# A change to a kernel

A Trainium2 kernel in Tile for eight cores. Each change is traced through the code before it is run; then its result is given, and at the end why.

## The inputs

From the reference program:

~~~python
kernel_name = 'mk_prb_d1_jaxref_r4_ee1492'
~~~

The reference program's inputs, by name, type and shape, before any split over the cores:

~~~text
L0_attn_x: bfloat16 [8, 1024, 256]
L0_attn_W1: bfloat16 [256, 1024]
L0_attn_b1: bfloat16 [1024]
L0_attn_W2: bfloat16 [256, 256]
L0_attn_b2: bfloat16 [256]
L0_attn_gamma: bfloat16 [256]
L0_attn_beta: bfloat16 [256]
L0_ffn_ln1_g: bfloat16 [256]
L0_ffn_ln1_b: bfloat16 [256]
L0_ffn_w1: bfloat16 [1024, 256]
L0_ffn_b1: bfloat16 [1024]
L0_ffn_ln2_g: bfloat16 [1024]
L0_ffn_ln2_b: bfloat16 [1024]
L0_ffn_w2: bfloat16 [256, 1024]
L0_ffn_b2: bfloat16 [256]
~~~

## The kernel

This version passes the check below.

~~~python
import concourse.tile as tile
import concourse.bass as bass
from concourse import mybir
from concourse.masks import make_identity
F32 = mybir.dt.float32
BF = mybir.dt.bfloat16
I32 = mybir.dt.int32
ALU = mybir.AluOpType
ACTF = mybir.ActivationFunctionType
AX = mybir.AxisListType
EPS = 1e-5
GROUP = [list(range(8))]
def input_shard_spec():
    return {"L0_attn_x": (("core_a", "core_b", "hbm"), None, None)}
def kernel(tc, ins, outs):
    with tc.manual_schedule(engines={mybir.EngineType.PE, mybir.EngineType.Activation, mybir.EngineType.DVE,
                                    mybir.EngineType.Pool, mybir.EngineType.SP}):
        _kernel(tc, ins, outs)
def _kernel(tc, ins, outs):
    nc = tc.nc
    P = 128
    x_d = ins["L0_attn_x"]
    out_v = outs[0].rearrange("r (p j) d -> p r (j d)", p=P)
    with (
        tc.tile_pool(name="cst", bufs=1) as cst,
        tc.tile_pool(name="wrk", bufs=4) as wrk,
        tc.tile_pool(name="big", bufs=1) as big,
        tc.tile_pool(name="att", bufs=4) as attp,
        tc.tile_pool(name="evr", bufs=2) as evp,
        tc.tile_pool(name="psu", bufs=2, space=bass.MemoryType.PSUM) as psu,
        tc.tile_pool(name="psa", bufs=1, space=bass.MemoryType.PSUM) as psa,
        tc.tile_pool(name="psm", bufs=1, space=bass.MemoryType.PSUM) as psm,
    ):
        def misc(shape, dt=F32):
            return psm.tile(shape, dt, name="misc")
        x_sb = cst.tile([P, 8, 256], BF, name="x_sb")
        xv = x_d[0].rearrange("(p j) d -> p j d", p=P)
        W1_sb = cst.tile([P, 2, 1024], BF, name="W1_sb")
        W1v = ins["L0_attn_W1"].rearrange("(c p) e -> p c e", p=P)
        vo = {}
        off = 0
        for nm in ("L0_attn_gamma", "L0_attn_beta", "L0_ffn_ln1_g",
                   "L0_ffn_ln1_b", "L0_ffn_ln2_g", "L0_ffn_ln2_b", "L0_ffn_b1"):
            vo[nm] = off
            off += ins[nm].shape[0] // P
        vecs = cst.tile([off, P], BF, name="vecs")
        def vload(eng, nm):
            n = ins[nm].shape[0] // P
            eng.dma_start(out=vecs[vo[nm]:vo[nm] + n, :], in_=ins[nm].rearrange("(a b) -> a b", b=P))
        nc.sync.dma_start(out=x_sb[:, 0:2, :], in_=xv[:, 0:2, :])
        nc.scalar.dma_start(out=x_sb[:, 2:4, :], in_=xv[:, 2:4, :])
        nc.sync.dma_start(out=W1_sb[:, :, 512:1024], in_=W1v[:, :, 512:1024])
        b1r = cst.tile([8, P], BF, name="b1r")
        nc.scalar.dma_start(out=b1r[:], in_=ins["L0_attn_b1"].rearrange("(a b) -> a b", b=P))
        bv_pad = cst.tile([P, 256], BF, name="bv_pad")
        nc.vector.memset(bv_pad[:], 0.0)
        ones_bf = cst.tile([P, 512], BF, name="ones_bf")
        nc.vector.memset(ones_bf[:], 1.0)
        nc.sync.dma_start(out=W1_sb[:, :, 256:512], in_=W1v[:, :, 256:512])
        nc.sync.dma_start(out=bv_pad[0:1, :], in_=ins["L0_attn_b1"].rearrange("(a b) -> a b", a=1)[:, 256:512])
        nc.sync.dma_start(out=x_sb[:, 4:8, :], in_=xv[:, 4:8, :])
        for nm in vo:
            vload(nc.sync, nm)
        nc.sync.dma_start(out=W1_sb[:, :, 0:256], in_=W1v[:, :, 0:256])
        w1_sb = cst.tile([P, 8, 256], BF, name="w1_sb")
        nc.sync.dma_start(out=w1_sb[:], in_=ins["L0_ffn_w1"].rearrange("(c p) d -> p c d", p=P))
        w2_sb = cst.tile([P, 2, 1024], BF, name="w2_sb")
        nc.sync.dma_start(out=w2_sb[:], in_=ins["L0_ffn_w2"].rearrange("(c p) h -> p c h", p=P))
        W2_sb = cst.tile([P, 2, 256], BF, name="W2_sb")
        nc.sync.dma_start(out=W2_sb[:], in_=ins["L0_attn_W2"].rearrange("(c p) d -> p c d", p=P))
        b2_bc = cst.tile([P, 2, 256], BF, name="b2_bc")
        for i, nm in enumerate(("L0_attn_b2", "L0_ffn_b2")):
            nc.sync.dma_start(out=b2_bc[:, i, :], in_=ins[nm].rearrange("(a b) -> a b", a=1).to_broadcast([P, 256]))
        dum = cst.tile([P, 1], F32, name="dum")
        epst = cst.tile([P, 1], F32, name="epst")
        nc.vector.memset(epst[:], EPS)
        nc.scalar.activation(dum[:], epst[:], ACTF.Sqrt, scale=1.0)
        pidx = cst.tile([P, 1], I32, name="pidx")
        nc.gpsimd.iota(pidx[:], pattern=[[0, 1]], base=0, channel_multiplier=1)
        mhalf = cst.tile([P, 8], F32, name="mhalf")
        nc.gpsimd.memset(mhalf[:], -0.5)
        ident = cst.tile([P, P], BF, name="ident")
        make_identity(nc, ident[:])
        vpad = cst.tile([P, 8, 2304], BF, name="vpad")
        masks = cst.tile([P, 2], F32, name="masks")
        pbit = cst.tile([P, 1], I32, name="pbit")
        warm = misc([P, 512])
        def warm_up(n):
            for _ in range(n):
                nc.tensor.matmul(warm[:], lhsT=ones_bf[:, 0:P], rhs=ones_bf[:], start=True, stop=True)
        warm_up(7)
        W2c = cst.tile([P, 2, 257], BF, name="W2c")
        W2f = cst.tile([P, 8, 257], BF, name="W2f")
        c256 = cst.tile([P, P], BF, name="c256")
        c1024 = cst.tile([P, P], BF, name="c1024")
        cmean = cst.tile([P, P], F32, name="cmean")
        def vzero(lo, hi):
            nc.gpsimd.memset(vpad[:, lo:hi, :].rearrange("p a b -> p (a b)").bitcast(F32), 0.0)
        def late_consts():
            nc.vector.tensor_scalar(pbit[:], pidx[:], 27, 31, op0=ALU.logical_shift_left, op1=ALU.logical_shift_right)
            nc.vector.tensor_copy(masks[:, 1:2], pbit[:])
            nc.vector.tensor_scalar(masks[:, 0:1], masks[:, 1:2], -1.0, 1.0, op0=ALU.mult, op1=ALU.add)
        late_consts()
        vzero(0, 2)
        vzero(2, 4)
        def later_consts():
            vzero(4, 8)
            nc.gpsimd.memset(c256[:], 1.0 / 256)
            nc.gpsimd.memset(c1024[:], 1.0 / 1024)
            nc.gpsimd.memset(cmean[:], 1.0 / 262144)
            nc.gpsimd.memset(W2c[:, :, 256:257], 1.0)
            nc.gpsimd.memset(W2f[:, :, 256:257], 1.0)
        mv = cst.tile([P, 8, 2], F32, name="mv")
        r1 = cst.tile([P, 8], F32, name="r1")
        r12 = cst.tile([P, 8], F32, name="r12")
        xn = cst.tile([P, 8, 256], BF, name="xn")
        xnT = cst.tile([P, 4, 2, 256], BF, name="xnT")
        b1T = cst.tile([P, 8], F32, name="b1T")
        vT = cst.tile([P, off], F32, name="vT")
        def vcol(nm, i):
            return vT[:, vo[nm] + i: vo[nm] + i + 1]
        def ln_stat(j):
            st = wrk.tile([P, 6], F32, name="bst")
            nc.vector.bn_stats(st[:], x_sb[:, j, :])
            nc.vector.bn_aggr(mv[:, j, :], st[:])
        def ln_r(j0, nj):
            ve = wrk.tile([P, 4], F32, name="ve")
            nc.gpsimd.tensor_scalar(ve[:, 0:nj], mv[:, j0:j0 + nj, 1], EPS, None, op0=ALU.add)
            nc.gpsimd.tensor_tensor(r1[:, j0:j0 + nj], ve[:, 0:nj], mhalf[:, 0:nj], op=ALU.pow)
        def ln_x(j):
            nc.vector.tensor_scalar(xn[:, j, :], x_sb[:, j, :], mv[:, j, 0:1], r1[:, j:j + 1],
                                    op0=ALU.subtract, op1=ALU.mult)
        def ln_r_act(j0, nj):
            sd = wrk.tile([P, 2], F32, name="sd")
            nc.scalar.activation(sd[:], mv[:, j0:j0 + nj, 1], ACTF.Sqrt, bias=epst[:], scale=1.0)
            return sd
        def bn(j):
            st = wrk.tile([P, 6], F32, name="bst")
            nc.vector.bn_stats(st[:], x_sb[:, j, :])
            return st
        def agg(j, st):
            nc.vector.bn_aggr(mv[:, j, :], st[:])
        st0 = bn(0)
        st1 = bn(1)
        agg(0, st0)
        agg(1, st1)
        sd01 = ln_r_act(0, 2)
        nc.scalar.activation(dum[:], epst[:], ACTF.Silu, scale=1.0)
        st2 = bn(2)
        nc.vector.reciprocal(r1[:, 0:2], sd01[:])
        tpb = misc([P, 8], BF)
        nc.tensor.transpose(tpb[:], b1r[:], ident[0:8, 0:8])
        ln_x(0)
        ln_x(1)
        nc.vector.tensor_copy(b1T[:], tpb[:])
        def tp_pair(jj, tp):
            for j in (2 * jj, 2 * jj + 1):
                for c in range(2):
                    o = (2 * c + j % 2) * P
                    nc.tensor.transpose(tp[:, o:o + P], xn[:, j, c * P:(c + 1) * P], ident[:])
        def tp_evac(jj, tp):
            nc.vector.tensor_copy(xnT[:, jj, :, :].rearrange("p c t -> p (c t)"), tp)
        tp0 = psa.tile([P, 1024], BF, name="av")
        tp_pair(0, tp0)
        tp_evac(0, tp0[:, 0:512])
        st3 = bn(3)
        agg(2, st2)
        agg(3, st3)
        ln_r(2, 2)
        later_consts()
        qT = cst.tile([P, 2, 1024], BF, name="qT")
        kT = cst.tile([P, 2, 1024], BF, name="kT")
        km = cst.tile([P, 2, 2, 1024], BF, name="km")
        uT = cst.tile([P, 2, 1024], BF, name="uT")
        PROJ = {"q": (qT, 512), "k": (kT, 768), "u": (uT, 0)}
        def proj_mm(o, nm, c, t0, n):
            base = PROJ[nm][1]
            for kc in range(2):
                rhs = xnT[:, t0 // 256, kc, :] if n == 256 else xnT[:, t0 // 256:t0 // 256 + 2, kc, :]
                nc.tensor.matmul(o[:, 0:n], lhsT=W1_sb[:, kc, base + c * P: base + (c + 1) * P], rhs=rhs,
                                 start=kc == 0, stop=kc == 1)
        def proj_evac(src, nm, c, t0, n):
            dst, base = PROJ[nm]
            nc.scalar.activation(dst[:, c, t0:t0 + n], src, ACTF.Silu, bias=b1T[:, base // P + c:base // P + c + 1], scale=1.0)
            if nm == "k":
                for par in range(2):
                    nc.vector.tensor_scalar(km[:, c, par, t0:t0 + n], kT[:, c, t0:t0 + n],
                                            masks[:, par:par + 1], None, op0=ALU.mult)
        def v_bank(pt, j0):
            for i in range(2):
                o = pt[:, i * 256:(i + 1) * 256]
                for kc in range(2):
                    nc.tensor.matmul(o, lhsT=xnT[:, j0 // 2, kc, i * P:(i + 1) * P], rhs=W1_sb[:, kc, 256:512],
                                     start=kc == 0, stop=False)
                nc.tensor.matmul(o, lhsT=ones_bf[:, 0:P], rhs=bv_pad[:], start=False, stop=True)
        def v_evac(pt, j0):
            src = pt.rearrange("p (b h e) -> p b h e", b=2, e=16)
            dst = vpad[:, j0:j0 + 2, :].rearrange("p j (h f) -> p j h f", f=144)[:, :, :, 0:16]
            nc.scalar.activation(dst, src, ACTF.Silu, scale=1.0)
        def proj_unit(*items):
            st = {}
            def S():
                pt = st["pt"] = psu.tile([P, 3, 512], F32, name="u")
                for bank, it in enumerate(items):
                    if it[0] == "v":
                        v_bank(pt[:, bank, :], it[1])
                    else:
                        proj_mm(pt[:, bank, :], *it)
            def A():
                pt = st["pt"]
                i = 0
                while i < len(items):
                    it = items[i]
                    if it[0] == "v":
                        v_evac(pt[:, i, :], it[1])
                        i += 1
                    else:
                        nm, c, t0, n = it
                        k = i + 1
                        while k < len(items) and items[k][0:3] == (nm, c, t0 + n):
                            n += items[k][3]
                            k += 1
                        proj_evac(pt[:, i:k, :].rearrange("p a b -> p (a b)")[:, 0:n], nm, c, t0, n)
                        i = k
            runs = []
            for it in items:
                if it[0] != "v" and runs and runs[-1][0] != "v" and it[0:3] == (runs[-1][0], runs[-1][1], runs[-1][2] + runs[-1][3]):
                    runs[-1] = runs[-1][0:3] + (runs[-1][3] + it[3],)
                else:
                    runs.append(it)
            return dict(S=S, A=A, V=None, att=False,
                        s=110 + sum(790 if it[0] == "v" else it[3] * 1.03 for it in items),
                        a=sum(480 if it[0] == "v" else 145 + it[3] / 1.2 for it in runs))
        s12 = cst.tile([P, 4], F32, name="s12")
        wq1 = cst.tile([P, 2, 1024], BF, name="wq1")
        wq2 = cst.tile([P, 8, 256], BF, name="wq2")
        xc = cst.tile([P, 8, 256], F32, name="xc")
        hT = cst.tile([P, 2, 1024], BF, name="hT")
        gT = cst.tile([P, 8, 1024], BF, name="gT")
        F_sb = cst.tile([P, 8, 258], F32, name="F_sb")
        wt1 = cst.tile([P, 8, 256], BF, name="wt1")
        wt2 = cst.tile([P, 2, 1024], BF, name="wt2")
        wg2 = w1_sb
        wga = cst.tile([P, 2, 256], BF, name="wga")
        cv = cst.tile([P, 256], F32, name="cv")
        ghs = cst.tile([P, 4], F32, name="ghs")
        rs = [cst.tile([P, 4], F32, name="rs%d" % i) for i in range(2)]
        thr = cst.tile([P, 4], F32, name="thr")
        def rowsum(w, i, hh):
            nc.vector.tensor_reduce(rs[i][:, hh:hh + 1], w[:, hh * 512:(hh + 1) * 512], axis=AX.X, op=ALU.add,
                                    apply_absolute_value=True)
        def mean_scale(i):
            pm = misc([P, 4])
            nc.tensor.matmul(pm[:], lhsT=cmean[:], rhs=rs[i][:], start=True, stop=True)
            nc.vector.tensor_reduce(s12[:, i:i + 1], pm[:], axis=AX.X, op=ALU.add)
            nc.vector.tensor_scalar(s12[:, i:i + 1], s12[:, i:i + 1], EPS, None, op0=ALU.max)
            nc.vector.tensor_scalar(thr[:, 2 * i:2 * i + 1], s12[:, i:i + 1], 0.5, None, op0=ALU.mult)
            nc.vector.tensor_scalar(thr[:, 2 * i + 1:2 * i + 2], s12[:, i:i + 1], -0.5, None, op0=ALU.mult)
        def ternary(dst, w, i, hh):
            sl = slice(hh * 512, (hh + 1) * 512)
            neg = wrk.tile([P, 512], BF, name="neg")
            nc.vector.tensor_scalar(neg[:], w[:, sl], thr[:, 2 * i + 1:2 * i + 2], None, op0=ALU.is_lt)
            nc.vector.scalar_tensor_tensor(dst[:, sl], w[:, sl], thr[:, 2 * i:2 * i + 1], neg[:],
                                           op0=ALU.is_gt, op1=ALU.subtract)
        def xn2_tile(j):
            t = wrk.tile([P, 256], BF, name="xn2")
            nc.vector.tensor_scalar(t[:], x_sb[:, j, :], mv[:, j, 0:1], r12[:, j:j + 1],
                                    op0=ALU.subtract, op1=ALU.mult)
            return t
        queue = []
        w1f = w1_sb[:].rearrange("p c d -> p (c d)")
        w2f = w2_sb[:].rearrange("p c h -> p (c h)")
        wt1f = wt1[:].rearrange("p c d -> p (c d)")
        wt2f = wt2[:].rearrange("p c h -> p (c h)")
        xn2 = {}
        bb = big.tile([P, 10, P], BF, name="bb")
        def add(pe, dve, fn, *args):
            queue.append((pe * 0.515 + 130 if pe else 0, dve, fn, args))
        def gap():
            add(0, -1, None)
        late = {"pe": 0.0, "dve": 0.0}
        def step_bg(room, span, before):
            pe = dve = cnt = 0
            while queue:
                p, d, fn, args = queue[0]
                if d < 0:
                    if cnt == 0:
                        queue.pop(0)
                    break
                if p and (cnt or p > room or late["dve"] > before + 200):
                    break
                if cnt and late["dve"] + dve + d > span + 200:
                    break
                if not cnt and not p and late["dve"] > span:
                    break
                queue.pop(0)
                fn(*args)
                pe += p
                dve += d
                cnt += 1
            late["dve"] = max(0.0, late["dve"] + dve - span)
            return pe
        def xnT_half1():
            tp = misc([P, 1024], BF)
            for jj in (2, 3):
                tp_pair(jj, tp[:, (jj - 2) * 512:(jj - 1) * 512])
            for jj in (2, 3):
                tp_evac(jj, tp[:, (jj - 2) * 512:(jj - 1) * 512])
        def vecs_T():
            tpv = misc([P, off], BF)
            nc.tensor.transpose(tpv[:], vecs[:], ident[0:off, 0:off])
            nc.vector.tensor_copy(vT[:], tpv[:])
            for c in range(2):
                nc.gpsimd.tensor_scalar(bb[:, c, :], ones_bf[:, 0:P], vcol("L0_attn_beta", c), None, op0=ALU.mult)
            for hc in range(8):
                nc.gpsimd.tensor_scalar(bb[:, 2 + hc, :], ones_bf[:, 0:P], vcol("L0_ffn_ln2_b", hc), None, op0=ALU.mult)
        def second_norm():
            vv = wrk.tile([P, 8], F32, name="vv")
            nc.gpsimd.tensor_mul(vv[:], r1[:], r1[:])
            nc.gpsimd.tensor_mul(vv[:], vv[:], mv[:, :, 1])
            nc.gpsimd.tensor_scalar(vv[:], vv[:], EPS, None, op0=ALU.add)
            nc.gpsimd.tensor_tensor(vv[:], vv[:], mhalf[:], op=ALU.pow)
            nc.gpsimd.tensor_mul(r12[:], r1[:], vv[:])
        def scale1():
            mean_scale(0)
            for k in range(2):
                nm = ("L0_ffn_ln1_g", "L0_ffn_ln1_b")[k]
                nc.vector.tensor_scalar(ghs[:, 2 * k:2 * k + 2], vT[:, vo[nm]:vo[nm] + 2], s12[:, 0:1], None, op0=ALU.mult)
        def hT_norm(j):
            xn2[j] = xn2_tile(j)
        def hT_make(gidx, c):
            tp = misc([P, 512], BF)
            for jj in range(4):
                nc.tensor.transpose(tp[:, jj * P:(jj + 1) * P], xn2[4 * gidx + jj][:, c * P:(c + 1) * P], ident[:])
            nc.vector.tensor_scalar(hT[:, c, gidx * 512:(gidx + 1) * 512], tp[:],
                                    ghs[:, c:c + 1], ghs[:, 2 + c:3 + c], op0=ALU.mult, op1=ALU.add)
        def wq1_make(c, hh):
            tp = misc([P, 512], BF)
            for i in range(4):
                nc.tensor.transpose(tp[:, i * P:(i + 1) * P], wt1[:, 4 * hh + i, c * P:(c + 1) * P], ident[:])
            nc.vector.tensor_copy(wq1[:, c, hh * 512:(hh + 1) * 512], tp[:])
        def wq2_make(hq):
            tp = misc([P, 2, 256], BF)
            for i in range(2):
                for c in range(2):
                    nc.tensor.transpose(tp[:, i, c * P:(c + 1) * P], wt2[:, c, (2 * hq + i) * P:(2 * hq + i + 1) * P], ident[:])
            nc.vector.tensor_copy(wq2[:, 2 * hq:2 * hq + 2, :], tp[:])
        def wg2_make(h0):
            for hc in range(h0, h0 + 4):
                nc.vector.tensor_scalar(wg2[:, hc, :], wq2[:, hc, :], vcol("L0_ffn_ln2_g", hc), None, op0=ALU.mult)
        def wga_make():
            for c in range(2):
                nc.vector.tensor_scalar(wga[:, c, :], W2_sb[:, c, :], vcol("L0_attn_gamma", c), None, op0=ALU.mult)
            nc.vector.tensor_add(cv[:], b2_bc[:, 0, :], b2_bc[:, 1, :])
        def W2c_make():
            cm = misc([P, 256])
            for c in range(2):
                nc.tensor.matmul(cm[:], lhsT=c256[:], rhs=wga[:, c, :], start=c == 0, stop=c == 1)
            cms = big.tile([P, 256], F32, name="cms")
            nc.vector.tensor_copy(cms[:], cm[:])
            for c in range(2):
                nc.gpsimd.tensor_sub(W2c[:, c, 0:256], wga[:, c, :], cms[:])
        def W2f_make():
            cm = misc([P, 256])
            for hc in range(8):
                nc.tensor.matmul(cm[:], lhsT=c1024[:], rhs=wg2[:, hc, :], start=hc == 0, stop=hc == 7)
            xn2["cms"] = big.tile([P, 256], F32, name="cms2")
            nc.vector.tensor_copy(xn2["cms"][:], cm[:])
        def W2f_sub(h0):
            nc.vector.tensor_sub(W2f[:, h0:h0 + 4, 0:256], wg2[:, h0:h0 + 4, :],
                                 xn2["cms"][:].rearrange("p (a d) -> p a d", a=1).to_broadcast([P, 4, 256]))
        def cv_a():
            pa = misc([P, 256])
            for c in range(2):
                nc.tensor.matmul(pa[:], lhsT=bb[:, c, :], rhs=W2_sb[:, c, :], start=c == 0, stop=c == 1)
            nc.vector.tensor_add(cv[:], cv[:], pa[:])
        def cv_b():
            pa = misc([P, 256])
            for hc in range(8):
                nc.tensor.matmul(pa[:], lhsT=bb[:, 2 + hc, :], rhs=wq2[:, hc, :], start=hc == 0, stop=hc == 7)
            nc.vector.scalar_tensor_tensor(cv[:], pa[:], s12[:, 1:2], cv[:], op0=ALU.mult, op1=ALU.add)
            for j in range(8):
                nc.gpsimd.tensor_add(xc[:, j, :], x_sb[:, j, :], cv[:])
        def stat2(j):
            ln_stat(j)
            ln_stat(j + 1)
            ln_r(j, 2)
        def xnT_q1():
            tp = psa.tile([P, 1024], BF, name="av")
            tp_pair(1, tp)
            tp_evac(1, tp[:, 0:512])
        add(0, 900, stat2, 4)
        add(0, 900, stat2, 6)
        for j in range(4, 8):
            add(0, 256, ln_x, j)
        add(1024, 662, xnT_half1)
        add(0, 1, second_norm)
        for hh in range(4):
            add(0, 602, rowsum, w1f, 0, hh)
        add(40, 106, vecs_T)
        add(512, 800, scale1)
        for hh in range(4):
            add(0, 800, ternary, wt1f, w1f, 0, hh)
        for j in range(4):
            add(0, 256, hT_norm, j)
        for hh in range(2):
            add(512, 331, wq1_make, 0, hh)
        for c in range(2):
            add(512, 452, hT_make, 0, c)
        for j in range(4, 8):
            add(0, 256, hT_norm, j)
        for hh in range(2):
            add(512, 331, wq1_make, 1, hh)
        for c in range(2):
            add(512, 452, hT_make, 1, c)
        for hh in range(4):
            add(0, 602, rowsum, w2f, 1, hh)
        add(512, 600, mean_scale, 1)
        for hh in range(4):
            add(0, 800, ternary, wt2f, w2f, 1, hh)
        add(0, 700, wga_make)
        for hq in range(4):
            add(512, 331, wq2_make, hq)
        add(512, 333, W2c_make)
        add(0, 520, wg2_make, 0)
        add(0, 520, wg2_make, 4)
        add(2048, 333, W2f_make)
        add(0, 1100, W2f_sub, 0)
        add(0, 1100, W2f_sub, 4)
        add(512, 335, cv_a)
        add(2048, 396, cv_b)
        def rsqrt_from(dst, S, Q, n, eps, cnt, lo=0, hi=128):
            m2 = wrk.tile([P, cnt], F32, name="m2%d" % cnt)
            nc.vector.scalar_tensor_tensor(m2[lo:hi], S, 1.0 / (n * n), S, op0=ALU.mult, op1=ALU.mult)
            var = wrk.tile([P, cnt], F32, name="var%d" % cnt)
            nc.vector.scalar_tensor_tensor(var[lo:hi], Q, 1.0 / n, m2[lo:hi], op0=ALU.mult, op1=ALU.subtract)
            nc.gpsimd.tensor_scalar(var[lo:hi], var[lo:hi], 0.0, eps, op0=ALU.max, op1=ALU.add)
            nc.gpsimd.tensor_tensor(dst, var[lo:hi], mhalf[lo:hi, 0:cnt], op=ALU.pow)
        rF = cst.tile([P, 8], F32, name="rF")
        def bg_ffn():
            pf = {}
            def part(j, hh):
                if hh == 0:
                    pf[j] = misc([P, 258])
                    gj = gT[:, :, j * P:(j + 1) * P]
                    pf[j, 1] = attp.tile([P, 8, P], BF, name="gsq", bufs=2)
                    nc.vector.tensor_mul(pf[j, 1][:], gj, gj)
                for hc in range(4 * hh, 4 * hh + 4):
                    nc.tensor.matmul(pf[j][:, 0:257], lhsT=gT[:, hc, j * P:(j + 1) * P], rhs=W2f[:, hc, :],
                                     start=hc == 0, stop=hc == 7)
            def sums(j):
                part(j, 1)
                for hc in range(8):
                    nc.tensor.matmul(pf[j][:, 257:258], lhsT=pf[j, 1][:, hc, :], rhs=ones_bf[:, 0:1],
                                     start=hc == 0, stop=hc == 7)
                nc.vector.tensor_copy(F_sb[:, j, :], pf[j][:])
            def factor(j0):
                sl = slice(j0, j0 + 4)
                rr = wrk.tile([P, 4], F32, name="rr")
                rsqrt_from(rr[:], F_sb[:, sl, 256], F_sb[:, sl, 257], 1024, EPS, 4)
                nc.gpsimd.tensor_mul(rF[:, sl], rr[:], s12[:, 1:2].to_broadcast([P, 4]))
            def fold(j):
                nc.vector.scalar_tensor_tensor(xc[:, j, :], F_sb[:, j, 0:256], rF[:, j:j + 1], xc[:, j, :],
                                               op0=ALU.mult, op1=ALU.add)
            for j in range(8):
                add(1028, 600, part, j, 0)
                add(1400, 333, sums, j)
                if j % 4 == 3:
                    add(0, 300, factor, j - 3)
                if j == 5:
                    for jj in range(4):
                        add(0, 396, fold, jj)
            for jj in range(4, 8):
                add(0, 396, fold, jj)
        zT = cst.tile([P, 2, 1024], BF, name="zT")
        zsq = cst.tile([P, 2, 1024], BF, name="zsq")
        Y_sb = F_sb
        rY = cst.tile([P, 8], F32, name="rY")
        yo = xn
        def y_matmul(py, q0, m, part=None):
            lo = q0 % P
            hi = lo + m
            for c in range(2):
                if part is None or part == c:
                    nc.tensor.matmul(py[lo:hi, 0:257], lhsT=zT[:, c, q0:q0 + m], rhs=W2c[:, c, :], start=c == 0, stop=c == 1)
        def q_matmul(py, q0, m):
            lo = q0 % P
            hi = lo + m
            for c in range(2):
                nc.tensor.matmul(py[lo:hi, 257:258], lhsT=zsq[:, c, q0:q0 + m], rhs=ones_bf[:, 0:1],
                                 start=c == 0, stop=c == 1)
        def bg_out(q0, n):
            m = min(n, P)
            lo = q0 % P
            hi = lo + m
            j0, nj = q0 // P, (n + P - 1) // P
            def ymul(j):
                py = misc([P, 258])
                y_matmul(py, j * P + lo, m)
                q_matmul(py, j * P + lo, m)
                nc.vector.tensor_copy(Y_sb[lo:hi, j, :], py[lo:hi, :])
            def factor():
                sl = slice(j0, j0 + nj)
                rsqrt_from(rY[lo:hi, sl], Y_sb[lo:hi, sl, 256], Y_sb[lo:hi, sl, 257], 256, EPS * 2.0 ** 20, nj, lo=lo, hi=hi)
            def fin(j):
                nc.vector.scalar_tensor_tensor(yo[lo:hi, j, :], Y_sb[lo:hi, j, 0:256], rY[lo:hi, j:j + 1], xc[lo:hi, j, :],
                                               op0=ALU.mult, op1=ALU.add)
            for j in range(j0, j0 + nj):
                add(800, 333, ymul, j)
            add(0, 300, factor)
            gap()
            for j in range(j0, j0 + nj):
                add(0, 396, fin, j)
                if nj == 1 or (j - j0) % 2 == 1:
                    add(0, 0, gather, j - min(1, nj - 1), min(2, nj), lo, hi)
        tail = {}
        def tail_pre(q0, m):
            py = tail["py"] = misc([P, 258])
            y_matmul(py, q0, m, 0)
        def tail_out(q0, m):
            j, lo, hi = q0 // P, q0 % P, q0 % P + m
            py = tail["py"]
            y_matmul(py, q0, m, 1)
            m2 = wrk.tile([P, 1], F32, name="m2t")
            nc.scalar.activation(m2[lo:hi], py[lo:hi, 256:257], ACTF.Square, scale=1.0 / 256)
            q_matmul(py, q0, m)
            var = wrk.tile([P, 1], F32, name="vart")
            nm2 = wrk.tile([P, 1], F32, name="nm2t")
            nc.vector.tensor_scalar(nm2[lo:hi], m2[lo:hi], -1.0, EPS * 2.0 ** 20, op0=ALU.mult, op1=ALU.add)
            nc.vector.scalar_tensor_tensor(var[lo:hi], py[lo:hi, 257:258], 1.0 / 256, m2[lo:hi], op0=ALU.mult, op1=ALU.max)
            sd = wrk.tile([P, 1], F32, name="sdt")
            nc.scalar.activation(sd[lo:hi], var[lo:hi], ACTF.Sqrt, bias=nm2[lo:hi], scale=1.0)
            nc.vector.reciprocal(rY[lo:hi, j:j + 1], sd[lo:hi])
            nc.vector.scalar_tensor_tensor(yo[lo:hi, j, :], py[lo:hi, 0:256], rY[lo:hi, j:j + 1], xc[lo:hi, j, :],
                                           op0=ALU.mult, op1=ALU.add)
            gather(j, 1, lo, hi)
        def gather(j0, nj, lo, hi):
            ev = evp.tile([P, 8, nj * 256], BF, name="ev%d_%d" % (nj, lo), bufs=nj)
            src = yo[lo:hi, j0:j0 + nj, :].rearrange("p j d -> p (j d)")
            with tc.collective(replica_groups=GROUP, shared_outs=[ev[lo:hi]], sems=1) as cc:
                (recv,) = cc.sems
                cc.remote_dma_broadcast_einops(ev[lo:hi], src, remote_sem=recv, repeat="R p f -> S p R f")
                cc.wait_inc(recv, 16, acquire=[ev[lo:hi]])
            nc.sync.dma_start(out=out_v[lo:hi, :, j0 * 256:(j0 + nj) * 256], in_=ev[lo:hi])
        def att_unit(blocks):
            st = {}
            def S():
                ut = st["ut"] = psu.tile([P, 3, 512], F32, name="u")
                for ki in range(max(512 // b["n"] for b in blocks)):
                    for i, b in enumerate(blocks):
                        n = b["n"]
                        if ki >= 512 // n:
                            continue
                        c, g, par = b["c"], b["g"], b["par"]
                        kt = b["kt0"] + ki
                        nc.tensor.matmul(ut[:, i, ki * n:(ki + 1) * n],
                                         lhsT=km[32 * g:32 * g + 32, c, par, kt * P:(kt + 1) * P],
                                         rhs=qT[32 * g:32 * g + 32, c, b["q0"]:b["q0"] + n],
                                         start=True, stop=True)
            def A():
                nb = len(blocks)
                at = st["at"] = attp.tile([P, 3, 512], BF, name="at")
                nc.scalar.activation(at[:, 0:nb, :].rearrange("p a b -> p (a b)"),
                                     st["ut"][:, 0:nb, :].rearrange("p a b -> p (a b)"), ACTF.Silu, scale=1.0)
            def V(part, tiled):
                at = st["at"]
                s0 = blocks[0]["sec"]
                mine = [(i, b) for i, b in enumerate(blocks) if (b["sec"] is s0) == (part == 0)]
                if not mine:
                    return
                sec = mine[0][1]["sec"]
                if sec["av"] is None:
                    sec["av"] = psa.tile([P, 512], F32, name="av")
                    tiled = False
                n = sec["n"]
                nk = 512 // n
                order = [(ki, i, b) for ki in range(nk) for i, b in mine]
                for ki, i, b in order:
                    hh = 2 * b["g"] + b["par"]
                    base = b["c"] * 1152 + hh * P
                    lo, hi = (32 * b["g"], 32 * b["g"] + 32) if tiled and sec["left"] > 1 else (0, P)
                    nc.tensor.matmul(sec["av"][lo:hi, 0:n], lhsT=vpad[:, b["kt0"] + ki, base + lo:base + hi],
                                     rhs=at[:, i, ki * n:(ki + 1) * n],
                                     start=sec["left"] == 64, stop=sec["left"] == 1)
                    sec["left"] -= 1
                if sec["left"] == 0:
                    sec["done"](sec)
            return dict(S=S, A=A, V=V, att=True, s=375, a=51 + 427 * len(blocks), nb=len(blocks), n=blocks[-1]["n"])
        pend = []
        units = []
        def flush():
            if pend:
                units.append(att_unit(list(pend)))
                pend.clear()
        def section(q0, n, c, specials=None, last=False):
            nk = 512 // n
            def done(sec):
                nc.vector.tensor_mul(zT[:, c, q0:q0 + n], sec["av"][:, 0:n], uT[:, c, q0:q0 + n])
                nc.vector.tensor_mul(zsq[:, c, q0:q0 + n], zT[:, c, q0:q0 + n], zT[:, c, q0:q0 + n])
                if c == 1:
                    if last:
                        tail_out(q0, n)
                    else:
                        bg_out(q0, n)
            sec = {"av": None, "left": 64, "done": done, "n": n}
            cnt = 0
            for ktg in range(8 // nk):
                for par in range(2):
                    for g in range(4):
                        if specials and cnt in specials:
                            for sp in specials[cnt]:
                                if sp == "flush":
                                    flush()
                                else:
                                    units.append(sp)
                        pend.append(dict(c=c, g=g, par=par, kt0=ktg * nk, q0=q0, n=n, sec=sec))
                        cnt += 1
                        if len(pend) == 3:
                            flush()
        def gelu_units():
            blks = [(hc, hf) for hf in range(2) for hc in range(8)]
            us = []
            i0 = 0
            for k in range(8):
                pool, nb = ((psu, 3), (psm, 1), (psu, 3), (psa, 1))[k % 4]
                bs = blks[i0:i0 + nb]
                i0 += nb
                def mk(bs, pool):
                    st = {}
                    def S():
                        if pool is psu:
                            st["pt"] = psu.tile([P, 3, 512], F32, name="u")
                        else:
                            st["pt"] = pool.tile([P, 1, 512], F32, name="misc" if pool is psm else "av")
                        for i, (hc, hf) in enumerate(bs):
                            for kc in range(2):
                                nc.tensor.matmul(st["pt"][:, i, :], lhsT=wq1[:, kc, hc * P:(hc + 1) * P],
                                                 rhs=hT[:, kc, hf * 512:(hf + 1) * 512], start=kc == 0, stop=kc == 1)
                    def A():
                        for i, (hc, hf) in enumerate(bs):
                            g = gT[:, hc, hf * 512:(hf + 1) * 512]
                            nc.scalar.activation(g, st["pt"][:, i, :], ACTF.Gelu, bias=vcol("L0_ffn_b1", hc), scale=1.0)
                    return dict(S=S, A=A, V=None, att=False, s=110 + 526 * len(bs), a=571 * len(bs), gelu=True)
                us.append(mk(bs, pool))
            def start_ffn(part, tiled):
                if part == 0:
                    bg_ffn()
            us[-1]["V"] = start_ffn
            return ["flush"] + us
        section(0, 256, 0, {
            6: [proj_unit(("k", 0, 256, 256), ("v", 2))],
            8: ["flush"],
            14: [proj_unit(("k", 0, 512, 512), ("v", 4))],
            16: ["flush"],
            19: [proj_unit(("v", 6), ("u", 0, 0, 512))],
            25: [proj_unit(("q", 0, 256, 512), ("q", 0, 768, 256))],
        })
        section(256, 512, 0, {
            10: [proj_unit(("k", 1, 0, 512), ("k", 1, 512, 512))],
            22: [proj_unit(("q", 1, 0, 512), ("q", 1, 512, 512))],
            34: [proj_unit(("u", 0, 512, 512), ("u", 1, 0, 512))],
            46: [proj_unit(("u", 1, 512, 512))],
        })
        section(0, 256, 1, {0: gelu_units()})
        section(256, 512, 1)
        section(768, 128, 0)
        section(768, 128, 1)
        section(896, 64, 0)
        section(896, 64, 1)
        section(960, 64, 0)
        section(960, 64, 1, last=True)
        flush()
        tpk = psu.tile([P, 3, 512], F32, name="u")
        proj_mm(tpk[:, 0, :], "k", 0, 0, 256)
        tpq = psu.tile([P, 3, 512], F32, name="u")
        proj_mm(tpq[:, 0, :], "q", 0, 0, 256)
        proj_evac(tpk[:, 0, 0:256], "k", 0, 0, 256)
        proj_evac(tpq[:, 0, 0:256], "q", 0, 0, 256)
        for j in range(2, 4):
            ln_x(j)
        vm = misc([P, 512])
        v_bank(vm, 0)
        v_evac(vm[:], 0)
        units[0]["S"]()
        xnT_q1()
        n = len(units)
        for i in range(n):
            u = units[i]
            nxt = units[i + 1] if i + 1 < n else None
            nn = units[i + 2] if i + 2 < n else None
            u["A"]()
            if nxt:
                nxt["S"]()
            before = late["pe"] + (nxt["s"] if nxt else 0)
            room = u["a"] - before
            if nxt and nn:
                room += max(0.0, nxt["a"] - nn["s"] - 250)
            vs = []
            vt = vf = 0
            for k, part in ((i - 2, 1), (i - 1, 0)):
                if k >= 0 and units[k]["V"]:
                    vs.append((units[k]["V"], part))
                    if units[k]["att"] and part == 0:
                        vt += 372
                        vf += 100 + 300 * units[k]["nb"]
            gelu = u.get("gelu") or (nxt and nxt.get("gelu"))
            pe = step_bg(-1 if gelu else room - vt, u["a"], before)
            full = i < n - 3 and pe < 250 and (nxt is None or nxt["att"]) and pe + vf <= room
            for V, part in vs:
                V(part, not full)
            late["pe"] = max(0.0, before + pe + (vf if full else vt) - u["a"])
        nc.scalar.activation(dum[:], epst[:], ACTF.Sqrt, scale=1.0)
        while queue:
            step_bg(1e9, 1e9, 1e9)
        tail_pre(960, 64)
        units[-2]["V"](1, True)
        units[-1]["V"](0, False)
        units[-1]["V"](1, False)
~~~

## The check

Each version is built for the chip and then run in the instruction-level simulator with its race detector on. The run must end, and the outputs must be finite and agree with the reference within bounds. A version can fail by a data race, a semaphore race, a deadlock, NaN or inf, wrong values, a read of memory that it has not written, or a refusal by the build. The simulator fills memory that was never written with NaN and refuses most reads of bytes that still belong to an earlier tile. Tile gives a tile its slot at its first write; tiles of one tag take their slots in the order in which the code first writes them, while other ready work may be reordered; a deadlock over slots is found when the kernel is built. The race detector takes semaphore waits and drains, with what follows from them, as order. Queue order serves between TensorE's matmuls and transposes, except in the row-tile case below; on another engine it does not order a compute instruction's write after an earlier compute instruction's read, whatever the distance. It also counts as data races, when nothing orders them, two engines on one PSUM bank and 32-partition quadrant, reads included; two matmuls from different row tiles of one tiling mode into one bank and quadrant; and two Pool instructions in which different Q7 cores both read or both write the same 16 partitions, the cores being counted from each operand's start partition. A wait on an engine's compute instruction covers its earlier compute instructions. Most reads of SBUF or PSUM bytes last written under another tensor's name are refused, padding included.

## Change 1, to the kernel above

~~~diff
--- before.py
+++ after.py
@@ -104,7 +104,7 @@
         vzero(0, 2)
         vzero(2, 4)
         def later_consts():
-            vzero(4, 8)
+            vzero(4, 6)
             nc.gpsimd.memset(c256[:], 1.0 / 256)
             nc.gpsimd.memset(c1024[:], 1.0 / 1024)
             nc.gpsimd.memset(cmean[:], 1.0 / 262144)
@@ -289,7 +289,7 @@
                     break
                 if p and (cnt or p > room or late["dve"] > before + 200):
                     break
-                if cnt and late["dve"] + dve + d > span + 200:
+                if cnt and (room > 1e8 or late["dve"] + dve + d > span + 200):
                     break
                 if not cnt and not p and late["dve"] > span:
                     break
@@ -360,10 +360,14 @@
             nc.vector.tensor_copy(cms[:], cm[:])
             for c in range(2):
                 nc.gpsimd.tensor_sub(W2c[:, c, 0:256], wga[:, c, :], cms[:])
-        def W2f_make():
-            cm = misc([P, 256])
-            for hc in range(8):
+        def W2f_make(h0):
+            if h0 == 0:
+                xn2["cm"] = misc([P, 256])
+            cm = xn2["cm"]
+            for hc in range(h0, h0 + 4):
                 nc.tensor.matmul(cm[:], lhsT=c1024[:], rhs=wg2[:, hc, :], start=hc == 0, stop=hc == 7)
+            if h0 == 0:
+                return
             xn2["cms"] = big.tile([P, 256], F32, name="cms2")
             nc.vector.tensor_copy(xn2["cms"][:], cm[:])
         def W2f_sub(h0):
@@ -374,10 +378,14 @@
             for c in range(2):
                 nc.tensor.matmul(pa[:], lhsT=bb[:, c, :], rhs=W2_sb[:, c, :], start=c == 0, stop=c == 1)
             nc.vector.tensor_add(cv[:], cv[:], pa[:])
-        def cv_b():
-            pa = misc([P, 256])
-            for hc in range(8):
+        def cv_b(h0):
+            if h0 == 0:
+                xn2["pa"] = misc([P, 256])
+            pa = xn2["pa"]
+            for hc in range(h0, h0 + 4):
                 nc.tensor.matmul(pa[:], lhsT=bb[:, 2 + hc, :], rhs=wq2[:, hc, :], start=hc == 0, stop=hc == 7)
+            if h0 == 0:
+                return
             nc.vector.scalar_tensor_tensor(cv[:], pa[:], s12[:, 1:2], cv[:], op0=ALU.mult, op1=ALU.add)
             for j in range(8):
                 nc.gpsimd.tensor_add(xc[:, j, :], x_sb[:, j, :], cv[:])
@@ -391,6 +399,8 @@
             tp_evac(1, tp[:, 0:512])
         add(0, 900, stat2, 4)
         add(0, 900, stat2, 6)
+        add(0, 0, vzero, 6, 8)
+        gap()
         for j in range(4, 8):
             add(0, 256, ln_x, j)
         add(1024, 662, xnT_half1)
@@ -424,11 +434,13 @@
         add(512, 333, W2c_make)
         add(0, 520, wg2_make, 0)
         add(0, 520, wg2_make, 4)
-        add(2048, 333, W2f_make)
+        add(1024, 0, W2f_make, 0)
+        add(1024, 333, W2f_make, 4)
         add(0, 1100, W2f_sub, 0)
         add(0, 1100, W2f_sub, 4)
         add(512, 335, cv_a)
-        add(2048, 396, cv_b)
+        add(1024, 0, cv_b, 0)
+        add(1024, 396, cv_b, 4)
         def rsqrt_from(dst, S, Q, n, eps, cnt, lo=0, hi=128):
             m2 = wrk.tile([P, cnt], F32, name="m2%d" % cnt)
             nc.vector.scalar_tensor_tensor(m2[lo:hi], S, 1.0 / (n * n), S, op0=ALU.mult, op1=ALU.mult)
@@ -466,7 +478,8 @@
                 add(1028, 600, part, j, 0)
                 add(1400, 333, sums, j)
                 if j % 4 == 3:
-                    add(0, 300, factor, j - 3)
+                    add(0, 500, factor, j - 3)
+                    gap()
                 if j == 5:
                     for jj in range(4):
                         add(0, 396, fold, jj)
@@ -507,7 +520,7 @@
                                                op0=ALU.mult, op1=ALU.add)
             for j in range(j0, j0 + nj):
                 add(800, 333, ymul, j)
-            add(0, 300, factor)
+            add(0, 500, factor)
             gap()
             for j in range(j0, j0 + nj):
                 add(0, 396, fin, j)
@@ -648,10 +661,10 @@
             us[-1]["V"] = start_ffn
             return ["flush"] + us
         section(0, 256, 0, {
-            6: [proj_unit(("k", 0, 256, 256), ("v", 2))],
-            8: ["flush"],
-            14: [proj_unit(("k", 0, 512, 512), ("v", 4))],
-            16: ["flush"],
+            6: [proj_unit(("k", 0, 256, 256))],
+            8: ["flush", proj_unit(("v", 2))],
+            14: [proj_unit(("k", 0, 512, 512))],
+            16: ["flush", proj_unit(("v", 4))],
             19: [proj_unit(("v", 6), ("u", 0, 0, 512))],
             25: [proj_unit(("q", 0, 256, 512), ("q", 0, 768, 256))],
         })
@@ -702,10 +715,14 @@
                     vs.append((units[k]["V"], part))
                     if units[k]["att"] and part == 0:
                         vt += 372
-                        vf += 100 + 300 * units[k]["nb"]
+                        vf += (280 if units[k]["n"] >= 256 else 310) * units[k]["nb"]
             gelu = u.get("gelu") or (nxt and nxt.get("gelu"))
             pe = step_bg(-1 if gelu else room - vt, u["a"], before)
-            full = i < n - 3 and pe < 250 and (nxt is None or nxt["att"]) and pe + vf <= room
+            if gelu and not u.get("gelu"):
+                while queue and queue[0][2] in (W2f_make, cv_b) and queue[0][3] == (4,):
+                    pe += step_bg(1e9, 1e9, 1e9)
+            blocked = queue and queue[0][0] and not late["dve"] > 200
+            full = i < n - 3 and pe < 250 and nxt and nxt["att"] and before + pe + vf <= u["a"] + 60 and not blocked
             for V, part in vs:
                 V(part, not full)
             late["pe"] = max(0.0, before + pe + (vf if full else vt) - u["a"])
~~~

### Trace

1. The diff, hunk by hunk.
 - `vzero(4, 8)` becomes `vzero(4, 6)`: Pool memset of `vpad`, blocks 6 and 7 left out.
 - `step_bg`: with `room > 1e8`, a second item in one call stops the loop.
 - `W2f_make(h0)` and `cv_b(h0)`: each splits its eight matmuls into two calls sharing one `misc` PSUM tile (tag "misc", one buffer), held in `xn2`.
 - Queue: `vzero, 6, 8` and a `gap()` after the two `stat2`; the two splits; `factor` cost 500, with a `gap()` in `bg_ffn`.
 - `proj_unit` lists: `("v", 2)` and `("v", 4)` become units after the flushes.
 - Main loop: new `vf`, a loop before the gelu units that flushes second halves, `blocked`, new `full`.

2. Unit order in the first section, by hand. U0 holds blocks 0-2, U1 3-5, U2 is k 256, U3 holds blocks 6-7, U4 is v 2, U5 8-10, U6 11-13, U7 k 512, U8 14-15, U9 v 4, U10 16-18, U11 `("v", 6), ("u", 0, 0, 512)`, U12 19-21, U13 22-24, U14 q. `S` of unit i+1 and `A` of unit i run in trip i; `V` follows one or two trips later. U5 needs `km` columns 256-511: written in trip 2, read in trip 4. Its `V` reads `vpad` 2-3 from trip 6, and v 2 is evacuated in trip 4. U10 needs `km` from 512: `A` of U7 is trip 7, `S` of U10 trip 9; v 4 lands in trip 9, its first `V` in trip 11. All written before read.

3. Does the delayed `vzero(6, 8)` come after `v_evac` of block 6 (trip 11), wiping values? Trip 0: `a`=1332, `stat2` runs (900); the second gives 1800 > 1532 and stops. Trip 1: `stat2` (900), then `vzero` (900+0 within 1532), then the gap stops the trip. So it is traced in trip 1, ten trips early, on Pool; Tile orders the overlapping ScalarE write after it. Its shape, two blocks of 2304 bf16 bitcast to F32, matches `vzero(0, 2)`. Blocks 6-7 are first read by `V` of U13 or later. Closed.

4. Does `xnT_half1` run before U7's `S` reads `xnT[:, 2:4]` in trip 6? The extra gap and units make this tight.
 - Trip 2: the gap is popped and the loop breaks; `late["pe"]` = 375+372-358.33 = 388.67.
 - Trip 3: `a`=905, next `s`=900, `before`=1288.67. Four `ln_x` run (1024 ≤ 1105); `xnT_half1` stops since `cnt` is 4. `late["dve"]`=119, `late["pe"]`=383.67.
 - Trip 4: `a`=480, `before`=758.67, room -278.67+707 = 428.33, less `vt` 372 = 56.33. The cost is 1024*0.515+130 = 657.36, too large. `late["pe"]`=650.67, `late["dve"]`=0.
 - Trip 5: `before`=1025.67, room 306.33 + (1332-637.36-250) = 750.97; `vt`=0, because U4 has `V=None`. 657.36 fits, so it runs, followed by `second_norm` and one rowsum.
 Trip 6 then traces U7's `S`. The write precedes by one trip, with margin 93.6 in the host arithmetic, which is deterministic. U9 (trip 8) and U11 (trip 10) come later.

5. Does everything the gelu units read exist by then? Section two adds 65 blocks (one pending plus 64), 22 units and four projections: U17 to U42, gelu from U43. The first gelu `S` is in trip 42. Trips 6 to 41 are 36. Remaining PE items through `hT_make` number ten: `vecs_T`, `scale1`, four `wq1_make`, four `hT_make`. A regular attention trip has room 957+707-372 = 1292 against 394 per item, and VectorE span 1332 against about 11.5k remaining work. Around twenty trips suffice even with whole-item granularity and some projection trips stalled. `vT` for the Gelu bias comes from `vecs_T`, earlier still.

6. Can the split `W2f_make` hold the sole `misc` slot while a gelu unit takes it, a slot deadlock? Between halves, only gelu units with `pool` psm can first-write a `misc` tile; other users are queue items behind the second half, or `tail_pre` after the queue empties. Gelu unit 0 uses psu; psm is unit 1, whose `S` is a trip later. In trip 42, `gelu` is true and `u` is not gelu, so `while queue and queue[0][2] in (W2f_make, cv_b) and queue[0][3] == (4,)` runs the second half. The earlier `step_bg(-1, ...)` in that trip cannot start a first half, as `p > room`. Later gelu trips also pass -1. With `room` 1e9 the new break limits each call to one item, so no new first half starts. The slot is then released by the `tensor_copy` or the `scalar_tensor_tensor`. Closed.

7. Do the halves accumulate correctly? `start=hc == 0` is only in the first call and `stop=hc == 7` only in the second; other PE work between them is in psu and psa banks. The PSUM page of the Trainium skill says that a starting matmul clears bits only in its own bank and quadrants, so the partial sum survives. The reader is traced in the second call only.

8. `full` versus tiled. `V` with `tiled` writes `[lo:hi]` with all 128 contraction rows, so these are column tiles in separate quadrants. The first call of a section sets `tiled = False`, so the start covers all four quadrants, and the last matmul is full. A full write adds zeros elsewhere because `vpad` is zeroed, blocks 6-7 included. Any mix gives the same sums. `blocked` as an empty list and `nxt` as None both evaluate harmlessly.

9. psu slots: a one-bank projection tile is evacuated by its own `A` before the second next `S`; banks it left alone were released with the earlier tile. Within an `S`, each bank holds one block, hence one row group.

10. The drain: each `step_bg(1e9, ...)` pops one item or one gap, so it ends. Order is unchanged; `fold` stays behind `factor`, and `Y_sb` (alias of `F_sb`) is written only by items queued after the folds. Block grouping after the gelu flush is as before, so `tail_out` meets the same sections.

11. Nothing found fails. The riskiest access is U7's read of `xnT[:, 2:4]`, closed by trip 5, where 657.36 fits in 750.97; next is the held `misc` slot, closed by the flush loop. The forecast is a pass.

Verdict before the run: it passes the check (chance of passing: 88 in 100).

### Result

The version passed the check.

## Why change 1 passed

A near version deadlocked:

~~~text
concourse.bass_interp.DeadlockException: Deadlock detected!
Tile misc_926 (needed by I-927, InstMatmult from kernel.py::650) is waiting for a slot of tag 'misc' (without tag= or offset=, a tile's tag is its name) of pool 'psm' (bufs=1); all of that tag's slots are held by misc_895.
If the tiles on a line above must be live at the same time, raise bufs= for their tag or give some of them another tag.
Core 0, ins I-928, InstMatmult from kernel.py::650 deadlocked waiting for instruction I-927, InstMatmult from kernel.py::650 to start in instruction I-928
[cut]
~~~

From that version to this one:

~~~diff
--- before.py
+++ after.py
@@ -290,5 +290,5 @@
                 if p and (cnt or p > room or late["dve"] > before + 200):
                     break
-                if cnt and late["dve"] + dve + d > span + 200:
+                if cnt and (room > 1e8 or late["dve"] + dve + d > span + 200):
                     break
                 if not cnt and not p and late["dve"] > span:
@@ -719,4 +719,7 @@
             gelu = u.get("gelu") or (nxt and nxt.get("gelu"))
             pe = step_bg(-1 if gelu else room - vt, u["a"], before)
+            if gelu and not u.get("gelu"):
+                while queue and queue[0][2] in (W2f_make, cv_b) and queue[0][3] == (4,):
+                    pe += step_bg(1e9, 1e9, 1e9)
             blocked = queue and queue[0][0] and not late["dve"] > 200
             full = i < n - 3 and pe < 250 and nxt and nxt["att"] and before + pe + vf <= u["a"] + 60 and not blocked
~~~

The easiest place to break was the single `misc` buffer of `psm`. After the split, `W2f_make(0)` and `cv_b(0)` each return with their tile still unread. The reader that frees it, `nc.vector.tensor_copy(xn2["cms"][:], cm[:])` or the `scalar_tensor_tensor` on `pa`, belongs to the second half.

During gelu trips `step_bg` gets room -1, so `p > room` stops any second half. Yet gelu unit 1 takes its own `misc` tile.

The line that keeps this right is `while queue and queue[0][2] in (W2f_make, cv_b) and queue[0][3] == (4,)`. It runs in trip 42, after `S` of gelu unit 0 (a `psu` tile) and before `S` of unit 1.

The near version lacks that loop. Its message says that misc_926, needed by a matmul, waits for the slot that misc_895 holds. Its line, kernel.py::650, counted from the hunk headers, is the `nc.tensor.matmul(st["pt"][:, i, :]` of `gelu_units`, so misc_926 is a gelu tile. By elimination misc_895 is a half-filled sum whose last matmuls come later in code: up to there only `W2f_make(0)` and `cv_b(0)` return with a `misc` tile that a later call still uses. The message does not say which of the two it is. The rule comes from the message: with bufs=1, two live tiles of one tag cannot coexist. The passing kernel before the change filled and read the tiles of `W2f_make` and `cv_b` inside one call each.

On a chip. No chip run of this version is shown, and a pass in the simulator leaves that open.

The trace in hindsight. Step 6 decided it: it found the slot held across the gelu units and closed it with the flush loop in trip 42. The near version's deadlock confirms that the doubt was real.

Step 5's "about 11.5k remaining work" is some 400 too high. After one rowsum in trip 5, the costs are 1806 + 106 + 800 + 3200 + 2048 + 1324 + 1808 = 11092. Its conclusion stands, but "Around twenty trips suffice" is an estimate, not a run of trips 6 to 41; the pass settles that doubt.

Step 4 recounts exactly: 657.36 against 750.97 in trip 5, before U7's `S` in trip 6. The pass also agrees with the unit orders in steps 2 and 3.

To carry over. When work on one PSUM tile is split over separately scheduled calls, check that nothing written between them first-writes another tile of the same single-buffer tag, including units that bypass the queue.
